# Cross-attention row maxima: the mask moves from the tensor engine's score matmuls to the vector engine's reduction

A Trainium2 kernel in raw Bass, reviewed for correctness before it was run.

## The reference

~~~python
import numpy as np
import jax
import jax.numpy as jnp
def _softmax(x, axis=-1):
    return jax.nn.softmax(x, axis=axis)
def _gelu(x):
    return jax.nn.gelu(x, approximate=True)
def _silu(x):
    return jax.nn.silu(x)
def _sigmoid(x):
    return jax.nn.sigmoid(x)
def _layernorm(x, axis=-1, eps=1e-05):
    m = jnp.mean(x, axis=axis, keepdims=True)
    v = jnp.var(x, axis=axis, keepdims=True)
    return (x - m) / jnp.sqrt(v + eps)
def _scatter_add(tgt, idx, src, axis=0):
    return tgt.at[idx].add(src)
def _segment_sum(src, seg, n):
    return jax.ops.segment_sum(src, seg, n)
kernel_name = 'mk_decoder_preln_d1_seqx_r4_e38185'
def setup_inputs(seed: int=0):
    np.random.seed(seed)
    _w = jnp.asarray
    def _rec_inputs():
        import jax
        import jax.numpy as jnp
        _rk = jax.random.key(seed)
        x = -0.0002928 + 1 * jax.random.normal(jax.random.fold_in(_rk, 1), (32, 256, 256), jnp.float32)
        _lenS = 256 - jax.random.randint(jax.random.fold_in(_rk, 7), (32,), 0, max(1, 256 // 4) + 1, jnp.int32)
        _lenS2 = 256 - jax.random.randint(jax.random.fold_in(_rk, 8), (32,), 0, max(1, 256 // 4) + 1, jnp.int32)
        _ctx_1024P = jax.random.normal(jax.random.fold_in(_rk, 11), (32, 16, 256), jnp.float32)
        _ctx_1024c = jax.random.dirichlet(jax.random.fold_in(_rk, 511), 0.3 * jnp.ones((16,), jnp.float32), (32, 256))
        _ctx_1024t = jnp.einsum('bsk,bkd->bsd', _ctx_1024c, _ctx_1024P)
        _ctx_1024t = _ctx_1024t * jax.lax.rsqrt(jnp.mean(jnp.square(_ctx_1024t)) + 1e-12) * 0.953939
        ctx_1024 = -1.39393e-06 + 0.999914 * (_ctx_1024t + 0.3 * jax.random.normal(jax.random.fold_in(_rk, 611), (32, 256, 256), jnp.float32))
        _validS = jnp.arange(256)[None, :] < _lenS[:, None]
        _validS2 = jnp.arange(256)[None, :] < _lenS2[:, None]
        _causal = jnp.tril(jnp.ones((256, 256), dtype=bool))
        mask_1x1xSxS2_ik0 = jnp.where(jnp.broadcast_to(_validS2[0:1, None, None, :], (1, 1, 256, 256)), 0, 1).astype(jnp.int32)
        return (x, ctx_1024, mask_1x1xSxS2_ik0)
    x, ctx_1024, mask_1x1xSxS2_ik0 = _rec_inputs()
    def _L0_attn_setup():
        import jax, jax.numpy as jnp
        import numpy as np
        B, S, E = (4, 512, 256)
        H, KVH = (16, 4)
        D = E // H
        QL, KVL = (64, 32)
        ROPE_BASE = 10000.0
        def _rope(x):
            d = x.shape[-1]
            inv_freq = 1.0 / ROPE_BASE ** (jnp.arange(0, d, 2, dtype=jnp.float32) / d)
            t = jnp.arange(x.shape[1], dtype=jnp.float32)
            freqs = jnp.outer(t, inv_freq)
            cos = jnp.cos(freqs)[None, :, None, :].astype(x.dtype)
            sin = jnp.sin(freqs)[None, :, None, :].astype(x.dtype)
            x1, x2 = (x[..., ::2], x[..., 1::2])
            r1 = x1 * cos - x2 * sin
            r2 = x1 * sin + x2 * cos
            return jnp.stack([r1, r2], axis=-1).reshape(x.shape)
        key = jax.random.key(seed)
        ks = jax.random.split(key, 7)
        s = 0.02
        return {'x': jax.random.normal(ks[0], (B, S, E), dtype=jnp.float32), 'Wqa': jax.random.normal(ks[1], (E, QL), dtype=jnp.float32) * s, 'Wqb': jax.random.normal(ks[2], (QL, E), dtype=jnp.float32) * s, 'Wkva': jax.random.normal(ks[3], (E, KVL), dtype=jnp.float32) * s, 'Wkvb': jax.random.normal(ks[4], (KVL, KVH * D * 2), dtype=jnp.float32) * s, 'Wout': jax.random.normal(ks[5], (E, E), dtype=jnp.float32) * s, 'bout': jax.random.normal(ks[6], (E,), dtype=jnp.float32) * s}
    _L0_attn_all = _L0_attn_setup()
    _L0_attn_in = {k: v for k, v in _L0_attn_all.items() if k in ('Wqa', 'Wqb', 'Wkva', 'Wkvb', 'Wout', 'bout')}
    del _L0_attn_all
    def _L0_xattn_setup():
        import jax, jax.numpy as jnp
        import numpy as np
        import math
        B, S, D, H = (2, 512, 256, 16)
        DK = D // H
        def _split_heads(x):
            b, s, _ = x.shape
            return x.reshape(b, s, H, DK).transpose(0, 2, 1, 3)
        key = jax.random.key(seed)
        ks = jax.random.split(key, 12)
        std = 1.0 / math.sqrt(D)
        inp = {'q': jax.random.normal(ks[0], (B, S, D), jnp.float32), 'k': jax.random.normal(ks[1], (B, S, D), jnp.float32), 'v': jax.random.normal(ks[2], (B, S, D), jnp.float32), 'mask': jnp.tril(jnp.ones((S, S), jnp.int32))[None, None, :, :], 'wq': jax.random.normal(ks[3], (D, D), jnp.float32) * std, 'bq': jax.random.normal(ks[4], (D,), jnp.float32) * std, 'wk': jax.random.normal(ks[5], (D, D), jnp.float32) * std, 'bk': jax.random.normal(ks[6], (D,), jnp.float32) * std, 'wv': jax.random.normal(ks[7], (D, D), jnp.float32) * std, 'bv': jax.random.normal(ks[8], (D,), jnp.float32) * std, 'wo': jax.random.normal(ks[9], (D, D), jnp.float32) * std, 'bo': jax.random.normal(ks[10], (D,), jnp.float32) * std}
        return inp
    _L0_xattn_all = _L0_xattn_setup()
    _L0_xattn_in = {k: v for k, v in _L0_xattn_all.items() if k in ('wq', 'bq', 'wk', 'bk', 'wv', 'bv', 'wo', 'bo')}
    del _L0_xattn_all
    def _L0_ffn_setup():
        import jax, jax.numpy as jnp
        import numpy as np
        EXP_W, MAN_W = (4, 3)
        EXP_MAC, MAN_MAC = (5, 10)
        B, S, D = (8, 512, 256)
        H = 4 * D
        def float_quantize(x, exp, man):
            bias = 2 ** (exp - 1) - 1
            min_exp = 1 - bias
            max_val = (2.0 - 2.0 ** (-man)) * 2.0 ** bias
            ax = jnp.abs(x)
            e = jnp.floor(jnp.log2(jnp.where(ax > 0, ax, 1.0)))
            e = jnp.maximum(e, float(min_exp))
            scale = jnp.exp2(e - man)
            q = jnp.round(x / scale) * scale
            q = jnp.where(jnp.abs(q) > max_val, jnp.sign(x) * jnp.inf, q)
            return jnp.where(ax == 0, x, q)
        key = jax.random.key(seed)
        k = jax.random.split(key, 5)
        return {'x': jax.random.normal(k[0], (B, S, D), dtype=jnp.float32), 'w1': jax.random.normal(k[1], (H, D), dtype=jnp.float32) * 0.02, 'b1': jax.random.normal(k[2], (H,), dtype=jnp.float32) * 0.02, 'w2': jax.random.normal(k[3], (D, H), dtype=jnp.float32) * 0.02, 'b2': jax.random.normal(k[4], (D,), dtype=jnp.float32) * 0.02}
    _L0_ffn_all = _L0_ffn_setup()
    _L0_ffn_in = {k: v for k, v in _L0_ffn_all.items() if k in ('w1', 'b1', 'w2', 'b2')}
    del _L0_ffn_all
    return {'x': x, 'ctx_1024': ctx_1024, 'mask_1x1xSxS2_ik0': mask_1x1xSxS2_ik0, 'L0_attn_Wqa': _L0_attn_in['Wqa'], 'L0_attn_Wqb': _L0_attn_in['Wqb'], 'L0_attn_Wkva': _L0_attn_in['Wkva'], 'L0_attn_Wkvb': _L0_attn_in['Wkvb'], 'L0_attn_Wout': _L0_attn_in['Wout'], 'L0_attn_bout': _L0_attn_in['bout'], 'L0_xattn_wq': _L0_xattn_in['wq'], 'L0_xattn_bq': _L0_xattn_in['bq'], 'L0_xattn_wk': _L0_xattn_in['wk'], 'L0_xattn_bk': _L0_xattn_in['bk'], 'L0_xattn_wv': _L0_xattn_in['wv'], 'L0_xattn_bv': _L0_xattn_in['bv'], 'L0_xattn_wo': _L0_xattn_in['wo'], 'L0_xattn_bo': _L0_xattn_in['bo'], 'L0_ffn_w1': _L0_ffn_in['w1'], 'L0_ffn_b1': _L0_ffn_in['b1'], 'L0_ffn_w2': _L0_ffn_in['w2'], 'L0_ffn_b2': _L0_ffn_in['b2']}
def reference(x, ctx_1024, mask_1x1xSxS2_ik0, L0_attn_Wqa, L0_attn_Wqb, L0_attn_Wkva, L0_attn_Wkvb, L0_attn_Wout, L0_attn_bout, L0_xattn_wq, L0_xattn_bq, L0_xattn_wk, L0_xattn_bk, L0_xattn_wv, L0_xattn_bv, L0_xattn_wo, L0_xattn_bo, L0_ffn_w1, L0_ffn_b1, L0_ffn_w2, L0_ffn_b2):
    import jax
    import jax.numpy as jnp
    def _L0_attn_ref(x, Wqa, Wqb, Wkva, Wkvb, Wout, bout):
        import jax, jax.numpy as jnp
        import numpy as np
        B, S, E = (4, 512, 256)
        H, KVH = (16, 4)
        D = E // H
        QL, KVL = (64, 32)
        ROPE_BASE = 10000.0
        def _rope(x):
            d = x.shape[-1]
            inv_freq = 1.0 / ROPE_BASE ** (jnp.arange(0, d, 2, dtype=jnp.float32) / d)
            t = jnp.arange(x.shape[1], dtype=jnp.float32)
            freqs = jnp.outer(t, inv_freq)
            cos = jnp.cos(freqs)[None, :, None, :].astype(x.dtype)
            sin = jnp.sin(freqs)[None, :, None, :].astype(x.dtype)
            x1, x2 = (x[..., ::2], x[..., 1::2])
            r1 = x1 * cos - x2 * sin
            r2 = x1 * sin + x2 * cos
            return jnp.stack([r1, r2], axis=-1).reshape(x.shape)
        b, s, _ = x.shape
        scale = D ** (-0.5)
        q = (x @ Wqa @ Wqb).reshape(b, s, H, D)
        kv = (x @ Wkva @ Wkvb).reshape(b, s, KVH, D, 2)
        k, v = (kv[..., 0], kv[..., 1])
        q = _rope(q)
        k = _rope(k)
        g = H // KVH
        k = jnp.repeat(k, g, axis=2)
        v = jnp.repeat(v, g, axis=2)
        scores = jnp.einsum('bqhd,bkhd->bhqk', q, k) * scale
        causal = jnp.triu(jnp.ones((s, s), dtype=bool), k=1)
        scores = jnp.where(causal[None, None], -jnp.inf, scores)
        w = jax.nn.softmax(scores, axis=-1)
        out = jnp.einsum('bhqk,bkhd->bqhd', w, v).reshape(b, s, E)
        return out @ Wout + bout
    def _L0_xattn_ref(q, k, v, mask, wq, bq, wk, bk, wv, bv, wo, bo):
        import jax, jax.numpy as jnp
        import numpy as np
        import math
        B, S, D, H = (2, 512, 256, 16)
        DK = D // H
        def _split_heads(x):
            b, s, _ = x.shape
            return x.reshape(b, s, H, DK).transpose(0, 2, 1, 3)
        query = _split_heads(q @ wq.T + bq)
        key_h = _split_heads(k @ wk.T + bk)
        value = _split_heads(v @ wv.T + bv)
        scale = 1.0 / math.sqrt(DK)
        scores = jnp.einsum('bhqd,bhkd->bhqk', query, key_h) * scale
        scores = jnp.where(mask == 0, jnp.float32(-1000000000.0), scores)
        attn = jax.nn.softmax(scores, axis=-1)
        x = jnp.einsum('bhqk,bhkd->bhqd', attn, value)
        x = x.transpose(0, 2, 1, 3).reshape(q.shape[0], -1, H * DK)
        return x @ wo.T + bo
    def _L0_ffn_ref(x, w1, b1, w2, b2):
        import jax, jax.numpy as jnp
        import numpy as np
        EXP_W, MAN_W = (4, 3)
        EXP_MAC, MAN_MAC = (5, 10)
        B, S, D = (8, 512, 256)
        H = 4 * D
        def float_quantize(x, exp, man):
            bias = 2 ** (exp - 1) - 1
            min_exp = 1 - bias
            max_val = (2.0 - 2.0 ** (-man)) * 2.0 ** bias
            ax = jnp.abs(x)
            e = jnp.floor(jnp.log2(jnp.where(ax > 0, ax, 1.0)))
            e = jnp.maximum(e, float(min_exp))
            scale = jnp.exp2(e - man)
            q = jnp.round(x / scale) * scale
            q = jnp.where(jnp.abs(q) > max_val, jnp.sign(x) * jnp.inf, q)
            return jnp.where(ax == 0, x, q)
        h = jax.nn.relu(jnp.einsum('bsd,hd->bsh', x, w1) + b1)
        hq = float_quantize(h, EXP_W, MAN_W)
        wq = float_quantize(w2, EXP_W, MAN_W)
        bq = float_quantize(b2, EXP_MAC, MAN_MAC)
        out = jnp.einsum('bsh,dh->bsd', hq, wq) + bq
        out = float_quantize(out, EXP_MAC, MAN_MAC)
        return out
    x = x + _L0_attn_ref(_layernorm(x, axis=-1), L0_attn_Wqa, L0_attn_Wqb, L0_attn_Wkva, L0_attn_Wkvb, L0_attn_Wout, L0_attn_bout)
    x = x + _L0_xattn_ref(_layernorm(x, axis=-1), ctx_1024, ctx_1024, mask_1x1xSxS2_ik0, L0_xattn_wq, L0_xattn_bq, L0_xattn_wk, L0_xattn_bk, L0_xattn_wv, L0_xattn_bv, L0_xattn_wo, L0_xattn_bo)
    x = x + _L0_ffn_ref(_layernorm(x, axis=-1), L0_ffn_w1, L0_ffn_b1, L0_ffn_w2, L0_ffn_b2)
    return x
_drawn_inputs = setup_inputs
def setup_inputs(seed=0):
    import zlib
    import numpy as np
    out = dict(_drawn_inputs(seed))
    spreads = {}
    factors = {'L0_attn_Wqa': 8.0,
     'L0_attn_Wqb': 8.0,
     'L0_attn_Wkva': 8.0,
     'L0_attn_Wkvb': 8.0,
     'L0_attn_Wout': 8.0,
     'L0_attn_bout': 14.952,
     'L0_xattn_bq': 17.064,
     'L0_xattn_bk': 64.0,
     'L0_ffn_b1': 36.218,
     'L0_ffn_b2': 16.046,
     'L0_xattn_bv': 5.256,
     'L0_xattn_bo': 4.833}
    for name, (base, spread) in spreads.items():
        noise = np.random.default_rng([zlib.crc32(name.encode()), seed]).standard_normal(out[name].shape)
        drawn = base * np.exp(spread * noise) if base else spread * noise
        out[name] = jnp.asarray(drawn.astype(out[name].dtype))
    for name, factor in factors.items():
        out[name] = (out[name] * factor).astype(out[name].dtype)
    return out
~~~

## The kernel before

This version passed the check below.

Parts that the change does not touch are left out, as marked.

~~~python
import concourse.bass as bass
from concourse import mybir
from contextlib import ExitStack
BATCH, SEQ, DM = 32, 256, 256
HEADS, KV_HEADS, HD = 16, 4, 16
QL, KVL, HIDDEN = 64, 32, 1024
GB = 2
NG = BATCH // GB
TOK = GB * SEQ
NBLK = TOK // 128
NC = DM // 128
HT = HIDDEN // 128
HPT = 128 // HD
TERMS = 6
KROWS = TERMS * HD
SROWS = KROWS + 3
Q_PART = (0, 0, 0, 1, 1, 2)
K_PART = (0, 1, 2, 0, 1, 0)
UNITS = GB * 2
BIG = 1.0e30
EPS = 1e-5
SCALE = HD ** -0.5
PROLOGUE = ["xnT1_0", "xnT1_1", "qa", "q0", "q1", "k", "v_0", "v_1", "maskT", "keepT"]
def body_users(prev, nxt):
    def p(*names):
        return list(names) if prev else []
    def n(*names):
        return list(names) if nxt else []
    return (["k2_0"] + p("m2T_1", "o2t0", "o2t1", "o2t2", "o2t3")
            + ["v2_0", "k2_1"] + p("oT2_0", "oT2_1") + ["m1T_0"] + p("out2_0", "out2_1")
            + ["v2_1", "m1T_1", "o1t0", "o1t1"] + p("xnT3_0", "xnT3_1") + ["o1t2"] + p("h0") + ["o1t3"]
            + n("xnT1_0", "xnT1_1") + ["oT1_0", "oT1_1"] + n("qa") + ["out1_0", "out1_1"]
            + n("q0", "q1") + p("h1") + n("k", "v_0", "v_1") + ["xnT2_0", "xnT2_1"] + p("h2") + ["q2_0", "q2_1"]
            + p("h3", "h4", "h5", "h6", "h7") + ["m2T_0"] + p("ffn0", "ffn1"))
END_USERS = (["m2T_1", "o2t0", "o2t1", "o2t2", "oT2_0", "o2t3", "out2_0", "oT2_1", "out2_1", "xnT3_0", "xnT3_1"]
             + [f"h{t}" for t in range(HT)] + ["ffn0", "ffn1"])
class Step:
    def __init__(self, users, first, i=0, per_iteration=0):
        assert per_iteration % 2 == 0
        self.place = {name: first + n for n, name in enumerate(users)}
        self.i, self.half = i, per_iteration // 2
    def bank(self, name):
        return self.place[name] % 2
    def before(self, name):
        n = self.place[name] // 2
        return n + self.i * self.half if self.half else n
    def this(self, name):
        return self.before(name) + 1
def steps():
    pro = PROLOGUE
    first, mid, last = body_users(False, True), body_users(True, True), body_users(True, False)
    b1 = len(pro) + len(first)
    b_last = b1 + (NG - 2) * len(mid)
    def body(i):
        if isinstance(i, int):
            return Step(first, len(pro)) if i == 0 else Step(last, b_last)
        return Step(mid, b1 - len(mid), i, len(mid))
    return Step(pro, 0), body, Step(END_USERS, b_last + len(last))
def positive(value):
    return not isinstance(value, int) or value > 0
def layer(nc, d):
    f32, bf16, fp16, fp8, i32 = (mybir.dt.float32, mybir.dt.bfloat16, mybir.dt.float16, mybir.dt.float8e4,
                                 mybir.dt.int32)
    ALU, ACT, AX = mybir.AluOpType, mybir.ActivationFunctionType, mybir.AxisListType
    PRO, BODY, END = steps()
    x_v = d["x"].rearrange("(g b) (k p) d -> g p (b k) d", b=GB, p=128)
    ctx_v = d["ctx"]
    y_v = d["y"].rearrange("(g b) (k p) d -> g p (b k) d", b=GB, p=128)
    with ExitStack() as stack:
        def sb(name, shape, dt=f32):
            return stack.enter_context(nc.sbuf_tensor(name, shape, dt))
        def sem(name):
            return stack.enter_context(nc.semaphore(name))
        wa = sb("wa", [128, NC, QL + KVL])
        wqb = sb("wqb", [QL, NC, 128])
        wk1 = sb("wk1", [QL + KVL, KV_HEADS * HD])
        wv1 = sb("wv1", [QL + KVL, KV_HEADS * HD])
        wout = sb("wout", [128, NC, DM])
        wq2 = sb("wq2", [128, NC, DM])
        wk2 = sb("wk2", [128, NC, DM])
        wv2 = sb("wv2", [128, NC, DM])
        wo2 = sb("wo2", [128, NC, DM])
        w1 = sb("w1", [128, NC, HIDDEN])
        w2q = sb("w2q", [128, HT, DM], fp8)
        b1 = sb("b1", [128, HT])
        bq2 = sb("bq2", [128, NC])
        bk2 = sb("bk2", [128, NC])
        bout = sb("bout", [128, DM])
        bo2 = sb("bo2", [128, DM])
        bv2 = sb("bv2", [128, DM])
        b2q = sb("b2q", [1, DM], fp16)
        cosq = sb("cosq", [128, SEQ])
        sinq = sb("sinq", [128, SEQ])
        cosk = sb("cosk", [KV_HEADS * HD, SEQ])
        sink = sb("sink", [KV_HEADS * HD, SEQ])
        ident = sb("ident", [128, 128])
        identb = sb("identb", [128, 128], bf16)
        causal_q = sb("causal_q", [128, 128], bf16)
        causal_k = sb("causal_k", [128, 128], bf16)
        keep = sb("keep", [128, 2])
        nokeep = sb("nokeep", [128, 2])
        cross_q = sb("cross_q", [128, 2, SEQ], bf16)
        cross_k = sb("cross_k", [128, SEQ], bf16)
        cross_bound = sb("cross_bound", [128, 2, SEQ], bf16)
        keep_row = sb("keep_row", [128, SEQ])
        minus_half = sb("minus_half", [128, NBLK])
        ones16 = sb("ones16", [1, 128], fp16)
        carrier = sb("carrier", [128, HT + 1 + 6 * GB])
        x_in = sb("x_in", [128, NBLK, DM])
        x1b = sb("x1b", [128, NBLK, DM])
        x2 = sb("x2", [128, NBLK, DM])
        x3 = sb("x3", [128, NBLK, DM])
        ffn16 = sb("ffn16", [128, NBLK, DM], fp16)
        stats = sb("stats", [128, NBLK, 6])
        moments = sb("moments", [128, NBLK, 2])
        vareps = sb("vareps", [128, NBLK])
        rstd = sb("rstd", [128, NBLK])
        xn1 = sb("xn1", [128, NBLK, DM])
        xn = sb("xn", [128, NBLK, DM])
        xnT3 = sb("xnT3", [128, NC, TOK])
        ctxT = sb("ctxT", [128, NC, TOK])
        qaT = sb("qaT", [QL + KVL, TOK])
        q1f = sb("q1f", [128, NC, TOK])
        k1f = sb("k1f", [KV_HEADS * HD, TOK])
        k1s = sb("k1s", [KV_HEADS * HD, TOK])
        q2f = sb("q2f", [128, GB, NC, SEQ])
        oT = q2f[:, :, :, :].rearrange("p b c q -> p (b c q)").rearrange("p (c t) -> p c t", c=NC)
        k2f = sb("k2f", [128, NC, TOK])
        q1s = k2f
        q1p = sb("q1p", [128, 3, NC, TOK], bf16)
        k1p = sb("k1p", [KV_HEADS * HD, 3, TOK], bf16)
        q2p = sb("q2p", [128, 3, GB, NC, SEQ], bf16)
        k2p = sb("k2p", [128, 3, NC, TOK], bf16)
        Q1 = sb("Q1", [SROWS, HEADS, TOK], bf16)
        K1 = sb("K1", [SROWS, KV_HEADS, TOK], bf16)
        Q2 = sb("Q2", [SROWS, GB, HEADS, SEQ], bf16)
        K2 = sb("K2", [SROWS, HEADS, TOK], bf16)
        V1 = sb("V1", [128, NBLK, KV_HEADS, 32])
        V2 = sb("V2", [128, NBLK, HEADS, 32])
        negmax = sb("negmax", [128, NBLK, HEADS])
        negrest = sb("negrest", [128, NBLK, HEADS])
        negparts = [sb(f"negparts{n}", [128, NBLK, 128], bf16) for n in range(2)]
        negT = [sb(f"negT{n}", [3 * HEADS, TOK], bf16) for n in range(2)]
        P = sb("P", [128, 4, 1024])
# ... lines 145 to 154 left out
        score = [stack.enter_context(nc.psum_tensor(f"score{n}", [128, 2, 512], f32)) for n in range(2)]
        o_ps = [stack.enter_context(nc.psum_tensor(f"o_ps{n}", [128, 512], f32)) for n in range(2)]
        small = [stack.enter_context(nc.psum_tensor(f"small{n}", [128, 512], f32)) for n in range(2)]
# ... lines 158 to 165 left out
        score_full = [sem(f"score_full{n}") for n in range(2)]
        score_free = [sem(f"score_free{n}") for n in range(2)]
        o_free = [sem(f"o_free{n}") for n in range(2)]
        pv_done = sem("pv_done")
# ... lines 170 to 188 left out
        parts = {"q1": q1p, "k1": k1p, "q2": q2p, "k2": k2p}
        stacks = {"q1": Q1, "k1": K1, "q2": Q2, "k2": K2}
        NEG_STEPS = 4
        LN_STEPS = 3
        N1, N2 = GB * 6, GB * 8
        TILE0 = {"S1": 0, "E1": N1, "S2": 2 * N1, "E2": 2 * N1 + N2}
        TILES = 2 * N1 + 2 * N2
        PV0 = {0: 0, 1: N1}
        PVS = N1 + N2
        assert TILES % 4 == 0 and PVS % 4 == 0
        TPU = (3, 4)
        FFN_FROM = 8
        LAG = 3
        BOUNDED = (N1 - 2, 3 * UNITS)
        def bounded(a, t):
            u, s = t // TPU[a], t % TPU[a]
            if a == 0:
                return t - (t > 2) if t not in (2, N1 - 1) else None
            return 3 * u + s if s < 3 else None
        def tile(phase, g, t):
            n = TILE0[phase] + t
            return n % 2, g * (TILES // 2) + n // 2
        def o_bank(a, g, u):
            n = a * UNITS + u
            return n % 2, g * UNITS + n // 2
        weights_self = [(wa, "wa"), (wqb, "wqb"), (cosq, "cosq"), (sinq, "sinq"), (cosk, "cosk"), (sink, "sink")]
        latent_rows = [(wk1, "wk1"), (wv1, "wv1")]
# ... lines 216 to 218 left out
        LOADS_SELF = len(weights_self) + len(latent_rows)
        LOADS = len(weights)
        block = stack.enter_context(nc.Block())
        @block.sync
        def _(sp):
            def put_part(name, n, g):
                ready = (part1, part2, part3)[n][name]
                sp.wait_ge(ready, g + 1)
                for t, p in enumerate(Q_PART if name[0] == "q" else K_PART):
                    if p != n:
                        continue
                    rows = stacks[name][HD * t:HD * t + HD]
                    if name == "k1":
                        sp.dma_start(rows, parts[name][:, n, :]).then_inc(stacked[name], 16)
                    else:
                        sp.dma_start(rows.rearrange("d (h c) t -> d h (c t)", c=NC),
                                     parts[name][:, n, :, :].rearrange("p c t -> p (c t)")).then_inc(stacked[name], 16)
            def put_query2(n, b, g):
                sp.wait_ge((part1, part2, part3)[n]["q2"], GB * g + b + 1)
                for t, p in enumerate(Q_PART):
                    if p == n:
                        sp.dma_start(Q2[HD * t:HD * t + HD, b].rearrange("d (h c) t -> d h (c t)", c=NC),
                                     q2p[:, n, b].rearrange("p c t -> p (c t)")).then_inc(stacked_q2[b], 16)
            def put_neg(st, a, b):
                name, at = f"m{a + 1}T_{b}", slice(SEQ * b, SEQ * b + SEQ)
                sp.wait_ge(small_free[st.bank(name)], st.this(name))
                to = Q1[KROWS:SROWS, :, at] if a == 0 else Q2[KROWS:SROWS, b]
                sp.dma_start(to, negT[a][:, at]).then_inc(neg_stacked[a][b], 16)
            sp.dma_start(x_in[:, :, :], x_v[0]).then_inc(x_loaded, 16)
# ... lines 248 to 299 left out
        def _(pool):
            G = nc.gpsimd
            G.memset(ident[:, :], 1.0).then_inc(made, 1)
            G.memset(identb[:, :], 1.0).then_inc(made, 1)
            G.memset(causal_q[:, :], 0.0).then_inc(made, 1)
            G.memset(causal_k[:, :], 0.0).then_inc(made, 1)
# ... lines 306 to 334 left out
            def add_ffn(st, g):
                pool.wait_ge(small_free[st.bank("ffn1")], st.this("ffn1"))
                pool.wait_ge(xn_ready[2], g + 1)
                G.tensor_tensor(x3[:, :, :], x3[:, :, :], ffn16[:, :, :], ALU.add).then_inc(y_ready, 1)
                pool.wait_ge(y_ready, g + 1)
                pool.dma_start(y_v[g], x3[:, :, :]).then_inc(y_stored, 16)
# ... lines 341 to 348 left out
            def rope_sum(name, s, g):
                pool.wait_ge(sine[name], g + 1)
                t = by_position(full[name])
                G.tensor_tensor(t, t, by_position(s), ALU.add).then_inc(whole[name], 1)
            def rest(name, g):
                pool.wait_ge(part1[name], g + 1)
# ... lines 355 to 362 left out
            def bound(g, t):
                b, before = tile("E1", g, t)
                pool.wait_ge(score_free[b], before + 1)
                heads = 4 if t % 3 < 2 else 8
                p = P[:, t % 4, :].rearrange("p (h q) -> p h q", h=heads)[:, :, 0:128]
# ... lines 368 to 412 left out
        def _(act):
            A = nc.scalar
# ... lines 415 to 433 left out
            def part(name, n, ready, done, g):
                act.wait_ge(ready[name], g + 1)
                t = full[name]
                A.activation(parts[name][:, n], t[(slice(None),) * len(t.shape)], ACT.Copy).then_inc(done[name], 1)
            def exponentials(st, a, g, with_keys=False):
                phase, n = ("E1", N1) if a == 0 else ("E2", N2)
                done = 0
# ... lines 441 to 447 left out
                for t in range(n):
                    b, before = tile(phase, g, t)
                    act.wait_ge(score_full[b], before + 1)
                    if positive(g * PVS + PV0[a] + t - 3):
                        act.wait_ge(pv_done, g * PVS + PV0[a] + t - 3)
                    A.activation(P[:, t % 4, :], score[b][:, :, :], ACT.Exp, scale=SCALE).then_inc(score_free[b], 1)
                    if t == 1 and with_keys:
                        keys(st, 0)
                    if t == 2:
# ... lines 457 to 463 left out
            def hidden(st, tiles):
                for t in tiles:
# ... lines 466 to 469 left out
                    A.activation(hq[:, t, :], bank[:, :], ACT.Relu, bias=b1[:, t:t + 1],
                                 saturate=False).then_inc(free, 1)
            def values1(st):
                for r in range(2):
# ... lines 474 to 500 left out
            part("q1", 1, rest1, part2, 0)
            for t in (K1, K2):
                A.activation(t[KROWS:SROWS, :, :], minus_half[KROWS:SROWS, 0:1].unsqueeze(2).broadcast_to(
                    [SROWS - KROWS, t.shape[1], TOK]), ACT.Copy, scale=-2.0)
            act.wait_ge(loaded, 16 * LOADS)
            def body(i, prev, nxt):
                st = BODY(i)
                if prev:
                    exponentials(st, 1, i - 1, with_keys=True)
                else:
                    keys(st, 0)
                keys(st, 1)
# ... lines 513 to 538 left out
                if prev:
                    ffn_out(st, 0)
                    ffn_out(st, 1)
            body(0, False, True)
            with act.Fori(1, NG - 1) as i:
                body(i, True, True)
            body(NG - 1, True, False)
            exponentials(END, 1, NG - 1)
            for b in range(GB):
                bk = END.bank(f"oT2_{b}")
                act.wait_ge(small_full[bk], END.this(f"oT2_{b}"))
                bank, free = small[bk], small_free[bk]
                A.activation(inT[:, :, SEQ * b:SEQ * b + SEQ], bank[:, :].rearrange("p (c q) -> p c q", c=NC),
                             ACT.Copy).then_inc(free, 1)
            turns(END, "xnT3_", xnT3)
            hidden(END, range(HT))
            for r in range(2):
                ffn_out(END, r)
        @block.vector
        def _(dve):
            V = nc.vector
            def chain(ins, sem_, value):
                ins.then_inc(sem_, 1)
                dve.wait_ge(sem_, value)
            def block_stats(src, blocks):
                for k in blocks:
                    last = V.bn_stats(stats[:, k, :], src[:, k, :])
                return last
            def norm_stats(n, src, g, blocks=range(NBLK)):
                last = block_stats(src, blocks)
                chain(last, ln_step[n], LN_STEPS * g + 1)
                V.memset(carrier[:, HT:HT + 1], 0.0)
                for k in range(NBLK):
                    last = V.bn_aggr(moments[:, k, :], stats[:, k, :])
                chain(last, ln_step[n], LN_STEPS * g + 2)
                V.tensor_scalar(vareps[:, :], moments[:, :, 1], EPS, None, ALU.add).then_inc(ln_step[n], 1)
            def norm_apply(n, src, g):
                dve.wait_ge(rstd_ready[n], g + 1)
                for k in range(NBLK):
                    last = V.tensor_scalar((xn1 if n == 0 else xn)[:, k, :], src[:, k, :], moments[:, k, 0:1], rstd[:, k:k + 1],
                                           ALU.subtract, ALU.mult)
                last.then_inc(xn_ready[n], 1)
            def row_max(a, g, t):
                b, before = tile(("S1", "S2")[a], g, t)
                dve.wait_ge(score_full[b], before + 1)
                s = score[b][:, :, :].rearrange("p c n -> p (c n)")
                if a == 0 and t % 6 >= 4:
                    k, h, w = 2 * (t // 6), 8 * (t % 6 - 4), 128
                elif a == 0:
                    k, h, w = 2 * (t // 6) + 1, 4 * (t % 6), SEQ
                else:
                    k, h, w = t // 4, 4 * (t % 4), SEQ
                V.tensor_reduce(negmax[:, k, h:h + 1024 // w], s.rearrange("p (h w) -> p h w", w=w), AX.X,
                                ALU.max, negate=True).then_inc(score_free[b], 1)
            def cut_max(a, g, t, b):
                for last in (t, t - 1):
                    n, before = tile(("S1", "S2")[a], g, last)
                    dve.wait_ge(score_free[n], before + 1)
                blocks, at = slice(NBLK // GB * b, NBLK // GB * (b + 1)), NEG_STEPS * (GB * g + b)
                m, r = negmax[:, blocks, :], negrest[:, blocks, :]
                p = [negparts[a][:, blocks, HEADS * k:HEADS * k + HEADS] for k in range(3)]
                chain(V.tensor_copy(p[0], m), neg_step[a], at + 1)
                V.tensor_tensor(r, m, p[0], ALU.subtract).then_inc(neg_step[a], 1)
                chain(V.tensor_tensor(p[1], m, p[0], ALU.subtract), neg_step[a], at + 3)
                V.tensor_tensor(p[2], r, p[1], ALU.subtract).then_inc(neg_step[a], 1)
            def normalise(st, a, u, g):
                bk = st.bank(f"o{a + 1}t{u}")
                dve.wait_ge(small_full[bk], st.this(f"o{a + 1}t{u}"))
                bank, free = small[bk], small_free[bk]
                s = bank[:, :].rearrange("p (k h n) -> p k h n", k=2, n=32)
                b, gp = u // 2, u % 2
                V.reciprocal(rsum[:, u % 2, :, :], s[:, :, :, HD]).then_inc(rsum_ready[a], 1)
                dve.wait_ge(rsum_ready[a], UNITS * g + u + 1)
                out = o[:, 2 * b:2 * b + 2, 128 * gp:128 * gp + 128].rearrange("p k (h n) -> p k h n", n=HD)
                V.tensor_tensor(out, s[:, :, :, 0:HD],
                                rsum[:, u % 2, :, :].unsqueeze(3).broadcast_to([128, 2, 8, HD]),
                                ALU.mult).then_inc(free, 1)
            def bound(g, t):
                b, before = tile("E2", g, t)
                dve.wait_ge(score_free[b], before + 1)
                p = P[:, t % 4, :].rearrange("p (h q) -> p h q", h=4)
                V.tensor_tensor(p, p, cross_bound[:, t % 2, :].unsqueeze(1).broadcast_to([128, 4, SEQ]),
                                ALU.min).then_inc(probs_masked[1], 1)
            def turns(st, name, out):
                for c in range(NC):
                    bk = st.bank(f"{name}{c}")
                    dve.wait_ge(small_full[bk], st.this(f"{name}{c}"))
                    bank, free = small[bk], small_free[bk]
                    V.tensor_copy(out[:, c, :], bank[:, :]).then_inc(free, 1)
            def residual(st, name, r, out, src):
# ... lines 629 to 631 left out
                V.tensor_tensor(out[:, 2 * r:2 * r + 2, :], bank[:, :].rearrange("p (k n) -> p k n", k=2),
                                src[:, 2 * r:2 * r + 2, :], ALU.add).then_inc(free, 1)
            def residual_done(st, name, r):
                dve.wait_ge(small_free[st.bank(f"{name}_{r}")], st.this(f"{name}_{r}"))
# ... lines 636 to 652 left out
            def query2(st, g, b):
# ... lines 654 to 656 left out
                for c in range(NC):
                    last = V.scalar_tensor_tensor(q2f[:, b, c, :], bank[:, SEQ * c:SEQ * c + SEQ], bq2[:, c:c + 1],
                                                  keep_row[:, :], ALU.add, ALU.mult)
                last.then_inc(free, 1)
            def query2_first(st, g, b):
# ... lines 662 to 671 left out
            def values2(st, r):
# ... lines 673 to 675 left out
                for k in range(2):
                    last = V.tensor_tensor(V2[:, 2 * r + k, :, 0:HD],
                                           bank[:, 256 * k:256 * k + 256].rearrange("p (h n) -> p h n", n=HD),
                                           bv2[:, :].rearrange("p (h n) -> p h n", n=HD), ALU.add)
                last.then_inc(free, 1)
            dve.wait_ge(x_loaded, 16)
# ... lines 682 to 691 left out
            dve.wait_ge(sine["q1"], 1)
            V.tensor_tensor(q, q, other, ALU.add).then_inc(whole["q1"], 1)
            V.memset(ones16[:, :], 1.0)
            dve.wait_ge(loaded, 16 * LOADS)
            V.tensor_copy(w2q[:, :, :], w2[:, :, :], saturate=False)
            V.tensor_copy(b2q[:, :], b2[0:1, :])
            rest("q1", 0)
# ... lines 699 to 702 left out
            V.tensor_copy(keep_w[:, :, :], keep[:, :].unsqueeze(2).broadcast_to([128, 2, 128]))
            chain(V.tensor_scalar(nokeep[:, :], keep[:, :], -1.0, 1.0, ALU.mult, ALU.add), mask_step, 4)
            for k in range(2):
                last = V.tensor_scalar(maskf[:, k, :], maskf[:, k, :], nokeep[:, k:k + 1], None, ALU.max)
            chain(last, mask_step, 5)
            chain(V.tensor_scalar(maskf[:, :, :], maskf[:, :, :], -1.0, BIG, ALU.add, ALU.mult), mask_step, 6)
            V.tensor_copy(cross_q[:, :, :], maskf[:, :, :]).then_inc(mask_step, 1)
            bk = PRO.bank("maskT")
            dve.wait_ge(small_full[bk], PRO.this("maskT"))
            bank, free = small[bk], small_free[bk]
            V.tensor_scalar(cross_bound[:, :, :], bank[:, :].rearrange("p (k q) -> p k q", k=2), BIG, None, ALU.add)
            V.tensor_copy(cross_k[:, :], bank[:, SEQ:2 * SEQ]).then_inc(free, 1)
            bk = PRO.bank("keepT")
# ... lines 716 to 725 left out
            def body(i, prev, nxt):
# ... lines 727 to 729 left out
                for t in range(N1):
                    row_max(0, i, t)
                    if prev and t in (1, 4):
                        normalise(st, 1, 2 if t == 1 else 3, i - 1)
                    if t == 5:
# ... lines 735 to 785 left out
                cut_max(1, i, N2 - 1, 1)
            body(0, False, True)
            with dve.Fori(1, NG - 1) as i:
                body(i, True, True)
            body(NG - 1, True, False)
            cross_bounds(END, NG - 1)
            for u in range(2, UNITS):
# ... lines 793 to 802 left out
            for r in range(2):
                dve.wait_ge(small_free[END.bank(f"ffn{r}")], END.this(f"ffn{r}"))
                at = slice(2 * r, 2 * r + 2)
                V.tensor_tensor(x3[:, at, :], x3[:, at, :], ffn16[:, at, :], ALU.add).then_inc(y_ready, 1)
        @block.tensor
        def _(pe):
            T = nc.tensor
            def again(m, n):
                ap = m[:, :]
                return ap.unsqueeze(1).broadcast_to([128, n, ap.shape[1]])
            def turned(st, name, src, c):
                bk = st.bank(name)
# ... lines 815 to 822 left out
            def features(st, name, w, src, cols, only=None):
# ... lines 824 to 826 left out
                if only in (None, 0):
                    pe.wait_ge(small_free[bk], st.before(name))
                for c in range(NC) if only is None else [only]:
                    last = T.matmul(bank[0:rows, :], w[:, c, cols], src[:, c, :], start=c == 0, stop=c == NC - 1)
                if only in (None, NC - 1):
# ... lines 832 to 865 left out
            def self_scores(g, tiles):
                for t in tiles:
                    b, s = t // 6, t % 6
                    n, before = tile("S1", g, t)
                    if positive(before):
                        pe.wait_ge(score_free[n], before)
                    if s < 4:
                        for j in range(4):
                            T.matmul(score[n][:, j // 2, SEQ * (j % 2):SEQ * (j % 2) + SEQ],
                                     Q1[0:KROWS, 4 * s + j, SEQ * b + 128:SEQ * b + 256],
                                     K1[0:KROWS, s, SEQ * b:SEQ * b + SEQ], start=j % 2 == 0, stop=False,
                                     skip_group_check=True)
                        for c in range(2):
                            last = T.matmul(score[n][:, c, :].rearrange("p (h k) -> p h k", h=2)[:, :, 128:256],
                                            identb[:, :], again(causal_q, 2), start=False, stop=True,
                                            skip_group_check=True)
                    else:
                        for j in range(8):
                            h = 8 * (s - 4) + j
                            T.matmul(score[n][:, j // 4, 128 * (j % 4):128 * (j % 4) + 128],
                                     Q1[0:KROWS, h, SEQ * b:SEQ * b + 128], K1[0:KROWS, h // 4, SEQ * b:SEQ * b + 128],
                                     start=j % 4 == 0, stop=False, skip_group_check=True)
                        for c in range(2):
                            last = T.matmul(score[n][:, c, :], identb[:, :],
                                            again(causal_q, 4), start=False, stop=True,
                                            skip_group_check=True)
                    last.then_inc(score_full[n], 1)
            def cross_scores(g, tiles):
                for t in tiles:
                    k, hg = t // 4, t % 4
                    b = k // 2
                    n, before = tile("S2", g, t)
                    if positive(before):
                        pe.wait_ge(score_free[n], before)
                    for c in range(2):
                        for j in range(2):
                            h = 4 * hg + 2 * c + j
                            T.matmul(score[n][:, c, SEQ * j:SEQ * j + SEQ],
                                     Q2[0:KROWS, b, h, 128 * (k % 2):128 * (k % 2) + 128],
                                     K2[0:KROWS, h, SEQ * b:SEQ * b + SEQ], start=j == 0, stop=False,
                                     skip_group_check=True)
                    for c in range(2):
                        last = T.matmul(score[n][:, c, :], identb[:, :],
                                        again(cross_q[:, k % 2, :], 2), start=False, stop=True,
                                        skip_group_check=True)
                    last.then_inc(score_full[n], 1)
            def self_shifted(g, t):
                u, s = t // 3, t % 3
                b, gp = u // 2, u % 2
                n, before = tile("E1", g, t)
                if positive(before):
                    pe.wait_ge(score_free[n], before)
                for c in range(2):
                    if s < 2:
                        kh = 2 * gp + s
                        last = T.matmul(score[n][:, c, :], K1[:, kh, SEQ * b:SEQ * b + 128],
                                        Q1[:, 4 * kh + 2 * c:4 * kh + 2 * c + 2, SEQ * b:SEQ * b + SEQ], start=True,
                                        stop=True, skip_group_check=True)
                    else:
                        kh = 2 * gp + c
                        last = T.matmul(score[n][:, c, :], K1[:, kh, SEQ * b + 128:SEQ * b + 256],
                                        Q1[:, 4 * kh:4 * kh + 4, SEQ * b + 128:SEQ * b + 256], start=True,
                                        stop=bounded(0, t) is not None, skip_group_check=True)
                if bounded(0, t) is None:
                    for c in range(2):
                        last = T.matmul(score[n][:, c, :], identb[:, :], again(causal_k, 4), start=False, stop=True,
                                        skip_group_check=True)
                last.then_inc(score_full[n], 1)
            def cross_shifted(g, t):
                u, s = t // 4, t % 4
                b, hg, kb = u // 2, 2 * (u % 2) + s // 2, s % 2
                n, before = tile("E2", g, t)
                if positive(before):
                    pe.wait_ge(score_free[n], before)
                for c in range(2):
                    for j in range(2):
                        h = 4 * hg + 2 * c + j
                        last = T.matmul(score[n][:, c, SEQ * j:SEQ * j + SEQ],
                                        K2[:, h, SEQ * b + 128 * kb:SEQ * b + 128 * kb + 128],
                                        Q2[:, b, h, :], start=j == 0,
                                        stop=bounded(1, t) is not None, skip_group_check=True)
                if bounded(1, t) is None:
                    for c in range(2):
                        last = T.matmul(score[n][:, c, :], identb[:, :], again(cross_k, 2), start=False, stop=True,
                                        skip_group_check=True)
                last.then_inc(score_full[n], 1)
            def times_v(a, g, t):
# ... lines 953 to 959 left out
                if m is None:
                    n, before = tile("E1" if a == 0 else "E2", g, t)
                    pe.wait_ge(score_free[n], before + 1)
                else:
                    pe.wait_ge(probs_masked[a], g * BOUNDED[a] + m + 1)
                end = s == TPU[a] - 1
                if a == 0 and s == 2:
                    runs = [(gg, 128, V1[:, 2 * b + 1, 2 * (u % 2) + gg, :], P[:, t % 4, 512 * gg + 128 * j:512 * gg + 128 * j + 128], j)
                            for gg in range(2) for j in range(4)]
                elif a == 0:
                    runs = [(s, 0, V1[:, 2 * b, 2 * (u % 2) + s, :], P[:, t % 4, SEQ * j:SEQ * j + SEQ], j) for j in range(4)]
                else:
                    gg, kb = s // 2, s % 2
                    runs = [(gg, 0, V2[:, 2 * b + kb, 4 * (2 * (u % 2) + gg) + j, :], P[:, t % 4, SEQ * j:SEQ * j + SEQ], j)
                            for j in range(4)]
                for gg, q0, v, p, j in runs:
                    last = T.matmul(o_ps[ob][32 * j:32 * j + 32, SEQ * gg + q0:SEQ * gg + SEQ], v, p, start=s == 0,
                                    stop=end, tile_position=(0, 32 * j), skip_group_check=True)
                last.then_inc(pv_done, 1)
            def unit_turn(st, a, g, u):
# ... lines 980 to 989 left out
            def attend(st, a, g, at_end):
                n = N1 if a == 0 else N2
                shifted = self_shifted if a == 0 else cross_shifted
                for t in range(n + LAG):
                    if t in (0, n // 2):
                        pe.wait_ge(neg_stacked[a][0 if t == 0 else 1], 16 * (g + 1))
                    if t < n:
                        shifted(g, t)
                    if t == 1 and at_end == "scores":
                        pe.wait_ge(ctx_loaded, 16 * (g + 2))
                        key2(st, 0)
                    if t == 1 and a == 0:
                        tokens(st, "v2", ctxT, wv2, 1)
                    if t == 2:
                        turn_max(st, a, g, 1)
                    if at_end == "norm3" and t == n:
                        pe.wait_ge(xn_ready[2], g)
                    if at_end == "norm3" and n <= t < n + NC:
                        turned(st, f"xnT3_{t - n}", xn, t - n)
                    if at_end == "scores" and t == n:
                        pe.wait_ge(stacked["q1"], 16 * TERMS * (g + 2))
                        pe.wait_ge(stacked["k1"], 16 * TERMS * (g + 2))
                    if at_end == "scores" and n <= t < n + 2:
                        self_scores(g + 1, [t - n])
                    if t >= LAG:
                        times_v(a, g, t - LAG)
                    u = (t - LAG - 2) // TPU[a] - 1
                    if t == TPU[a] * (u + 1) + LAG + 2 and 0 <= u < UNITS - 1:
                        unit_turn(st, a, g, u)
            def heads_turned(st, a):
# ... lines 1020 to 1023 left out
            def tokens(st, name, src, w, r, only=None):
                bk = st.bank(f"{name}_{r}")
                bank, filled = small[bk], small_full[bk]
                if only in (None, 0):
                    pe.wait_ge(small_free[bk], st.before(f"{name}_{r}"))
                for k in range(2) if only is None else [only]:
                    for c in range(NC):
                        at = 128 * (2 * r + k)
# ... lines 1032 to 1035 left out
            def turn_max(st, a, g, b):
# ... lines 1037 to 1041 left out
                for k in range(NBLK // GB):
                    last = T.transpose(bank[:, :].bitcast(bf16)[:, 128 * k:128 * k + 128],
                                       negparts[a][:, NBLK // GB * b + k, :], identb[:, :])
                last.then_inc(filled, 1)
            def key2(st, c, only=None):
# ... lines 1047 to 1256 left out
def kernel(**inputs):
# ... lines 1258 to 1262 left out
    d = {k: nc.dram_tensor(f"in_{k}", v.shape, mybir.dt.from_np(v.dtype), kind="ExternalInput").ap()
         for k, v in arrays.items()}
    d["y"] = nc.dram_tensor("out_y", (BATCH, SEQ, DM), mybir.dt.float32, kind="ExternalOutput").ap()
# ... lines 1266 to 1269 left out
~~~

## The change

The first pass of cross attention needs only the masked maximum of each score row, so the mask does not have to be added in PSUM. The change drops the two identity matmuls per S2 tile. The vector engine adds `cross_q`, negates and takes the running minimum in one `tensor_tensor_reduce` per head, which gives `negmax` directly. The elementwise result goes to a small bf16 scratch tile, `masked`, that nothing reads. Self attention keeps its `tensor_reduce`.

~~~diff
--- before.py
+++ after.py
@@ -17,8 +17,9 @@
 Q_PART = (0, 0, 0, 1, 1, 2)
 K_PART = (0, 1, 2, 0, 1, 0)
 UNITS = GB * 2
 BIG = 1.0e30
+MOST = 3.0e38
 EPS = 1e-5
 SCALE = HD ** -0.5
 PROLOGUE = ["xnT1_0", "xnT1_1", "qa", "q0", "q1", "k", "v_0", "v_1", "maskT", "keepT"]
 def body_users(prev, nxt):
@@ -99,8 +100,9 @@
         causal_k = sb("causal_k", [128, 128], bf16)
         keep = sb("keep", [128, 2])
         nokeep = sb("nokeep", [128, 2])
         cross_q = sb("cross_q", [128, 2, SEQ], bf16)
+        masked = sb("masked", [128, SEQ], bf16)
         cross_k = sb("cross_k", [128, SEQ], bf16)
         cross_bound = sb("cross_bound", [128, 2, SEQ], bf16)
         keep_row = sb("keep_row", [128, SEQ])
         minus_half = sb("minus_half", [128, NBLK])
@@ -580,15 +582,21 @@
                 last.then_inc(xn_ready[n], 1)
             def row_max(a, g, t):
                 b, before = tile(("S1", "S2")[a], g, t)
                 dve.wait_ge(score_full[b], before + 1)
+                if a == 1:
+                    k, h = t // 4, 4 * (t % 4)
+                    for j in range(4):
+                        last = V.tensor_tensor_reduce(masked[:, :], score[b][:, j // 2, SEQ * (j % 2):SEQ * (j % 2) + SEQ],
+                                                      cross_q[:, k % 2, :], -1.0, MOST, ALU.add, ALU.min,
+                                                      negmax[:, k, h + j:h + j + 1])
+                    last.then_inc(score_free[b], 1)
+                    return
                 s = score[b][:, :, :].rearrange("p c n -> p (c n)")
-                if a == 0 and t % 6 >= 4:
+                if t % 6 >= 4:
                     k, h, w = 2 * (t // 6), 8 * (t % 6 - 4), 128
-                elif a == 0:
+                else:
                     k, h, w = 2 * (t // 6) + 1, 4 * (t % 6), SEQ
-                else:
-                    k, h, w = t // 4, 4 * (t % 4), SEQ
                 V.tensor_reduce(negmax[:, k, h:h + 1024 // w], s.rearrange("p (h w) -> p h w", w=w), AX.X,
                                 ALU.max, negate=True).then_inc(score_free[b], 1)
             def cut_max(a, g, t, b):
                 for last in (t, t - 1):
@@ -899,16 +907,12 @@
                         pe.wait_ge(score_free[n], before)
                     for c in range(2):
                         for j in range(2):
                             h = 4 * hg + 2 * c + j
-                            T.matmul(score[n][:, c, SEQ * j:SEQ * j + SEQ],
-                                     Q2[0:KROWS, b, h, 128 * (k % 2):128 * (k % 2) + 128],
-                                     K2[0:KROWS, h, SEQ * b:SEQ * b + SEQ], start=j == 0, stop=False,
-                                     skip_group_check=True)
-                    for c in range(2):
-                        last = T.matmul(score[n][:, c, :], identb[:, :],
-                                        again(cross_q[:, k % 2, :], 2), start=False, stop=True,
-                                        skip_group_check=True)
+                            last = T.matmul(score[n][:, c, SEQ * j:SEQ * j + SEQ],
+                                            Q2[0:KROWS, b, h, 128 * (k % 2):128 * (k % 2) + 128],
+                                            K2[0:KROWS, h, SEQ * b:SEQ * b + SEQ], start=j == 0, stop=True,
+                                            skip_group_check=True)
                     last.then_inc(score_full[n], 1)
             def self_shifted(g, t):
                 u, s = t // 3, t % 3
                 b, gp = u // 2, u % 2
~~~

## The check

The check is the build for the chip, then a run in the instruction-level simulator with its race detector on. The run must end, and the outputs must be finite and agree with the reference within bounds. The ways it can end:

A. it passes
B. a data race: two accesses to the same memory (SBUF, PSUM or DRAM) that nothing orders, a PSUM bank conflict among them
C. a semaphore race: a wait that different increments can meet, or an increment or clear that is not ordered with a wait and can change what the wait sees
D. deadlock or hang: instructions wait on each other for ever, whether the build finds the cycle, the simulator stops, or the run times out
E. NaN or inf turns up in an output or on the way
F. wrong values: finite, but they differ from the reference by more than the check allows
G. a read of memory that was never written or still holds another tile's data, or an access out of bounds
H. the build refuses the kernel: no space, an operand or instruction that the hardware rules do not allow, or a check of the builder such as low-precision accumulation
I. the chip stops the program with an error

## The review, before the run

**PSUM accumulation in `cross_scores`.** Each `score[n][:, c, :]` is 512 fp32, one bank. The j = 0 matmul starts the bank and so clears its written-bits. The j = 1 matmul has `start=False`, meets clear bits on its own 256 columns and overwrites. The Trainium skill's PSUM page gives this as a valid idiom for disjoint columns. `cross_shifted` already uses the same flags on its bounded tiles (`start=j == 0`, stop true). All 1024 columns are written before DVE reads them.

**Semaphore counts.** `last` is now the c = 1, j = 1 matmul, so there is still one `score_full` increment per S2 tile. `row_max` puts one `score_free` increment on the fourth reduction. The `before` values from `tile` therefore still hold in the first, looped and last bodies. `cut_max` waits for both last tiles before it reads `negmax`. Marking only the last of several DVE instructions has a precedent in `query2`, where two instructions read the PSUM bank and only `last` increments `free`.

**Indices.** PE writes head `4*hg + 2*c + j` at bank c, column 256·j. DVE's flat j reads bank `j // 2`, column `SEQ * (j % 2)`, and stores to `h + j`. These agree. `cross_q[:, k % 2, :]` is the query block that the removed identity matmul used, with queries on partitions and keys on the free axis.

**Ordering of `cross_q`.** DVE writes it once in the prologue. Many DVE waits on PE results lie between that write and the first S2 tile, starting with the `maskT` wait. Nothing rewrites it in the visible code.

**Numerics.** The expected operation is min(3e38, −(s + mask)). A masked key gives about +1e30 and never wins. The prologue raises `maskf` with `nokeep`, so a fully masked row becomes unmasked. 3e38 is finite in fp32 and 1e30 fits bf16. If the reduction saw bf16-rounded values, the shift would move slightly but equally for numerator and denominator, so softmax would tolerate it. Applying the scale to `in0` alone would be wrong, because masked keys would then give −1e30 and win the minimum. The negation with `MOST` as seed points to the whole sum being scaled.

**Operands.** Only one tensor input comes from PSUM, which satisfies the one-PSUM-input rule on the skill's PSUM page. The other input and both outputs are in SBUF, and `negmax` is fp32. The positional order (scale, scalar, op0, op1, accumulator) cannot be confirmed from the visible code, since nothing else calls this builder. A wrong order could be a build failure.

**Space.** The visible tiles total about 195 KB per partition. Plausible sizes for the hidden `o`, `hq`, `inT` and `rsum` bring that to about 207.6 KB, against about 212,800 bytes (about 208 KiB) usable. `masked` adds 512 bytes. It probably fits, but the margin depends on hidden lines.

**Least trusted place: `masked`.** Four reductions per tile write the same 256 columns back to back, and eight tiles follow each other per trip. Within a tile no wait orders one write after the previous one; `score_full` for the next tile comes from PE and need not follow DVE's last write. Nothing reads `masked`, so no value can go wrong. The writes come from one engine, and the skill describes the VectorE queue as strict FIFO. The kernel's `chain` calls guard same-engine read-after-write, a different hazard. A detector that demanded a semaphore for same-engine write-after-write would report it here.

**Deadlock.** No wait was added, and PE waits on the same `score_free` values as before.

Chances: A 0.66, B 0.12, C 0.01, D 0.02, E 0.02, F 0.05, G 0.01, H 0.10, I 0.01.

Forecast: A

## The result

The version failed with a data race.

~~~text
RaceCondition: Single-core race (core 0)
WRITE(masked) without proper synchronization with prior op WRITE(masked) which is DVE instruction #115, but this WRITE is only synchronized with DVE instructions through #113.
Prior Instruction I-1429 : DVE TENSOR_TENSOR_REDUCE_ADD_MIN wait:S[score_full0]>=13 out=[dt.bfloat16@masked_set:[[256, 128], [1, 256]], dt.float32@negmax_set:[[64, 128], [1, 1]]] in=[dt.float32@score0_set:[[1024, 128], [1, 256]], dt.bfloat16@cross_q_set:[[512, 128], [1, 256]], 300000000000000000000000000000000000000, -1] isa_opcode=174 verify=True op_name=TENSOR_TENSOR_REDUCE_ADD_MIN rd1_en=True subdim=0 shape=CustomDveShape.TTSS imm2=0.0 row=1 perf_max=0 stateful=False 
Current Instruction I-1430 : DVE TENSOR_TENSOR_REDUCE_ADD_MIN out=[dt.bfloat16@masked_set:[[256, 128], [1, 256]], dt.float32@negmax_set+1:[[64, 128], [1, 1]]] in=[dt.float32@score0_set+256:[[1024, 128], [1, 256]], dt.bfloat16@cross_q_set:[[512, 128], [1, 256]], 300000000000000000000000000000000000000, -1] isa_opcode=174 verify=True op_name=TENSOR_TENSOR_REDUCE_ADD_MIN rd1_en=True subdim=0 shape=CustomDveShape.TTSS imm2=0.0 row=1 perf_max=0 stateful=False 
~~~

## The repair

A later version passed the same check. Against the failing version:

~~~diff
--- before.py
+++ after.py
@@ -95,25 +95,24 @@
         cosk = sb("cosk", [KV_HEADS * HD, SEQ])
         sink = sb("sink", [KV_HEADS * HD, SEQ])
         ident = sb("ident", [128, 128])
         identb = sb("identb", [128, 128], bf16)
         causal_q = sb("causal_q", [128, 128], bf16)
         causal_k = sb("causal_k", [128, 128], bf16)
         keep = sb("keep", [128, 2])
         nokeep = sb("nokeep", [128, 2])
         cross_q = sb("cross_q", [128, 2, SEQ], bf16)
-        masked = sb("masked", [128, SEQ], bf16)
         cross_k = sb("cross_k", [128, SEQ], bf16)
         cross_bound = sb("cross_bound", [128, 2, SEQ], bf16)
         keep_row = sb("keep_row", [128, SEQ])
         minus_half = sb("minus_half", [128, NBLK])
         ones16 = sb("ones16", [1, 128], fp16)
-        carrier = sb("carrier", [128, HT + 1 + 6 * GB])
+        carrier = sb("carrier", [128, HT + 3 + 6 * GB])
         x_in = sb("x_in", [128, NBLK, DM])
         x1b = sb("x1b", [128, NBLK, DM])
         x2 = sb("x2", [128, NBLK, DM])
         x3 = sb("x3", [128, NBLK, DM])
         ffn16 = sb("ffn16", [128, NBLK, DM], fp16)
         stats = sb("stats", [128, NBLK, 6])
         moments = sb("moments", [128, NBLK, 2])
         vareps = sb("vareps", [128, NBLK])
         rstd = sb("rstd", [128, NBLK])
@@ -579,20 +578,22 @@
                 for k in range(NBLK):
                     last = V.tensor_scalar((xn1 if n == 0 else xn)[:, k, :], src[:, k, :], moments[:, k, 0:1], rstd[:, k:k + 1],
                                            ALU.subtract, ALU.mult)
                 last.then_inc(xn_ready[n], 1)
             def row_max(a, g, t):
                 b, before = tile(("S1", "S2")[a], g, t)
                 dve.wait_ge(score_full[b], before + 1)
                 if a == 1:
                     k, h = t // 4, 4 * (t % 4)
+                    at = HT + 1 + 6 * GB + t % 2
+                    V.memset(carrier[:, at:at + 1], 0.0)
                     for j in range(4):
-                        last = V.tensor_tensor_reduce(masked[:, :], score[b][:, j // 2, SEQ * (j % 2):SEQ * (j % 2) + SEQ],
+                        last = V.tensor_tensor_reduce(P[:, 2 + t % 2, SEQ * j:SEQ * j + SEQ], score[b][:, j // 2, SEQ * (j % 2):SEQ * (j % 2) + SEQ],
                                                       cross_q[:, k % 2, :], -1.0, MOST, ALU.add, ALU.min,
                                                       negmax[:, k, h + j:h + j + 1])
                     last.then_inc(score_free[b], 1)
                     return
                 s = score[b][:, :, :].rearrange("p c n -> p (c n)")
                 if t % 6 >= 4:
                     k, h, w = 2 * (t // 6), 8 * (t % 6 - 4), 128
                 else:
                     k, h, w = 2 * (t // 6) + 1, 4 * (t % 6), SEQ
~~~

## Which parts matter

Each of these was run through the same check:

- only the part of the repair at lines 110 to 110 (from `carrier = sb("carrier", [128, HT + 1 + 6 * GB])`) of the failing version: failed with a data race, as before
- only the part of the repair at lines 588 to 589 (from `for j in range(4):`) of the failing version: was refused by the build ("IndexError: slice (Some(21), Some(22), None) for dimension 1 is out of range [0, 21] for [128, 21] /   line 559, in layer: @block.vector /   line 797, in _: body(0, False, True)")
- the repair without its part at lines 104 to 104 (from `masked = sb("masked", [128, SEQ], bf16)`) of the failing version: passed the check
- the repair without its part at lines 110 to 110 (from `carrier = sb("carrier", [128, HT + 1 + 6 * GB])`) of the failing version: was refused by the build ("IndexError: slice (Some(21), Some(22), None) for dimension 1 is out of range [0, 21] for [128, 21] /   line 558, in layer: @block.vector /   line 796, in _: body(0, False, True)")

## Why

The fault is the output operand of the new reduction, `V.tensor_tensor_reduce(masked[:, :], score[b][:, j // 2, ...`. It stands inside `for j in range(4):`, so four consecutive DVE instructions write the same 256 bf16 columns on all 128 partitions. No wait stands between them. Only the fourth carries an increment, `last.then_inc(score_free[b], 1)`.

The two instructions in the message can be placed:
- `TILE0["S2"]` is 2·12 = 24, so `tile("S2", 0, 0)` gives bank 0 with `before` = 12.
- The wait `S[score_full0]>=13` is therefore `before + 1` for S2 tile 0 of the first body.
- I-1429 reads `score0_set` at offset 0 and writes `negmax_set`, so it is j = 0.
- I-1430 reads `score0_set+256` and writes `negmax_set+1`, so it is j = 1.

Both write `masked_set:[[256, 128], [1, 256]]`. I-1430 carries no wait, so it knows only the DVE completions that earlier waits had shown, "through #113". The prior write is #115. Two writes of the same bytes are unordered, and the detector stops at the first such pair of the first S2 tile. Here it does not take the Vector engine's program order as an ordering between overlapping writes. The `negmax` columns are different for each j and raise nothing.

The same pattern holds for j = 2 and 3, and between j = 3 of one tile and j = 0 of the next where no `cut_max` stands between them. Tile t+1 lies in the other score bank, so its `score_full` need not follow DVE's release of tile t.

The repair sends the elementwise result to `P[:, 2 + t % 2, SEQ * j:SEQ * j + SEQ]`. Within a tile the four writes fall in four disjoint quarters of a 1024-column slot. Neighbouring tiles use different slots.

The same bytes return at tile t+2, which uses the same score bank as tile t. PE's `pe.wait_ge(score_free[n], before)` for tile t+2 needs the release by tile t's fourth reduction. DVE's `dve.wait_ge(score_full[b], before + 1)` then needs PE. The rewrite is thus ordered by a full semaphore round trip. This removes the unordered overlap; it does not merely silence the check.

Slots 2 and 3 of `P` also serve the exponentials. Tiles E2 2 and 3 are the first of that phase to write them. Through the score banks they come after S2 tiles 14 and 15, the last to use those slots. Some of the ordering on the E1 side runs through lines left out, and the passing run stands for it.

The other parts:
- Removing the declaration of `masked` is irrelevant, because the repair without that part passed.
- Widening `carrier` alone failed with the race, as before. It is needed only because the new memset writes columns 21 and 22, while HT + 1 + 6·GB is 21. Without it the build raises the `IndexError`.
- The memset `V.memset(carrier[:, at:at + 1], 0.0)` was never run apart from the change of output. It stands before the four reductions, so it cannot order j = 0 against j = 1.

Whether the memset is needed for some other reason is not settled. Nor is which instruction #114 is. Giving `masked` two sets of four 256-column slices, indexed by t % 2 and j, should order the writes as well, if SBUF has room for its 4 KiB per partition (not run).

## On a chip

On the code shown, only the checker objects: the change names `masked` solely as the output of the reductions, so no order of those writes can alter a result. The Trainium skill's VectorE page says that the gap between consecutive Vector operations is not a data-visibility fence, but what it measured is stale reads after writes, not two writes to the same bytes. What silicon does with such a pair is not shown.

## The review in hindsight

The review found the place. It named `masked` as least trusted, saw that within a tile no wait orders one write after the next and that `score_full` of the next tile need not follow DVE's last write. It gave the exact condition for a report, and then kept A at 0.66 and B at 0.12.

The step that went wrong is the weight put on "The writes come from one engine, and the skill describes the VectorE queue as strict FIFO." The sentence is true, but queue order was taken as an ordering that the detector would probably accept, and "nothing reads `masked`" was weighed as if it answered the race question. A lack of readers answers whether values are right, not whether two writes are ordered.

The code offered a test. The visible runs of DVE instructions without a wait between them write disjoint slices: `stats[:, k, :]`, `moments[:, k, :]`, `q2f[:, b, c, :]`, `V2[:, 2 * r + k, :, 0:HD]`. `rsum[:, u % 2, :, :]` alternates. `masked[:, :]` was the one visible output rewritten whole by successive instructions with no wait between them. The precedent drawn from `query2` covers one increment for several readers of a bank, not overlapping writes.

One count was also off. "eight tiles follow each other per trip" should be sixteen, since `N2` is GB·8, which makes 64 writes of `masked` per trip.

## What to carry to other kernels

When an instruction gains an output that nobody reads, treat that output as a real buffer: list every instruction that writes it and find the wait between each pair that overlaps. Under this detector, two Vector-engine instructions that write the same bytes need a semaphore path or an explicit drain between them, or separate bytes, even if the data is thrown away. For a scratch written in a loop, give each unsynchronised write its own slice, and before a slice is reused, check that a wait shows its earlier write complete, for example through the release and refill of the bank it follows.
